# A change to a kernel

A Trainium2 kernel in raw Bass. Each change is traced through the code before it is run; then its result is given, and at the end why.

## The inputs

From the reference program:

~~~python
kernel_name = 'mk_cond_seq_d2_seqx_r2_47a4c6'
~~~

The reference program's inputs, by name, type and shape:

~~~text
x: float32 [8, 512, 512]
cond_2048: float32 [8, 1024]
mask_BxS_ik0: int32 [8, 512]
L0_cond_norm_scale: float32 [512]
L0_cond_norm_bias: float32 [512]
L0_cond_Wq: float32 [512, 512]
L0_cond_bq: float32 [512]
L0_cond_Wk: float32 [512, 512]
L0_cond_bk: float32 [512]
L0_cond_Wv: float32 [512, 512]
L0_cond_bv: float32 [512]
L0_cond_film_emb_W: float32 [1024, 1024]
L0_cond_film_emb_b: float32 [1024]
L0_cond_film_norm_scale: float32 [512]
L0_cond_film_norm_bias: float32 [512]
L0_cond_film_out_W: float32 [512, 512]
L0_cond_film_out_b: float32 [512]
L1_cond_ln1_g: float32 [512]
L1_cond_ln1_b: float32 [512]
L1_cond_Wqkv: float32 [512, 1536]
L1_cond_bqkv: float32 [1536]
L1_cond_Wproj: float32 [512, 512]
L1_cond_bproj: float32 [512]
L1_cond_W_ada: float32 [1024, 1536]
L1_cond_b_ada: float32 [1536]
L1_cond_W_in: float32 [512, 2048]
L1_cond_W_conv: float32 [1024, 1, 4]
L1_cond_b_conv: float32 [1024]
L1_cond_W_x: float32 [1024, 96]
L1_cond_W_dt: float32 [64, 1024]
L1_cond_b_dt: float32 [1024]
L1_cond_A_log: float32 [1024, 16]
L1_cond_D_param: float32 [1024]
L1_cond_W_out: float32 [1024, 512]
L1_cond_ln2_g: float32 [1024]
L1_cond_ln2_b: float32 [1024]
L1_cond_W_full: float32 [1024, 512]
L1_cond_b_full: float32 [512]
~~~

## The kernel

This version passes the check below. Parts that the changes do not touch are left out, as marked.

~~~python
from contextlib import ExitStack
import numpy as np
import concourse.bass as bass
from concourse import mybir
ALU = mybir.AluOpType
ACT = mybir.ActivationFunctionType
F32 = mybir.dt.float32
I32 = mybir.dt.int32
AX = mybir.AxisListType.X
P = 128
B, T, D, E = 8, 512, 512, 1024
TT, DC, EC = T // P, D // P, E // P
H0, DH0 = 16, 32
H1, DH1 = 8, 64
DI, N, RANK, TAPS = 1024, 16, 64, 4
# ... lines 16 to 21 stand in the diff
    ("L0_cond_film_norm_scale", 0, DC), ("L0_cond_film_norm_bias", 0, DC),
    ("L1_cond_ln1_g", 0, DC), ("L1_cond_ln1_b", 0, DC), ("L1_cond_bqkv", 0, 2 * DC),
    ("L1_cond_b_conv", 0, IC), ("L1_cond_b_dt", 0, IC), ("L1_cond_D_param", 0, IC),
# ... lines 25 to 34 left out
        self.eng, self.sem, self.per = eng, sem, per
# ... lines 36 to 43 left out
class Ring:
    def __init__(self, banks, full, emptied, uses):
        assert len(uses) % 2 == 0
        self.banks, self.full, self.emptied, self.uses = banks, full, emptied, uses
# ... lines 48 to 52 left out
    def done(self, b, use):
        i = self.names.index(use)
        mine = [k for k, (_, e) in enumerate(self.uses) if e == self.uses[i][1]]
        return self.emptied[self.uses[i][1]], b * len(mine) + (mine.index(i) + 1)
    def wait_free(self, pe, b, use):
# ... lines 58 to 60 left out
        elif not (isinstance(b, int) and b == 0):
            mine = [k for k, (_, e) in enumerate(self.uses) if e == self.uses[i][1]]
            pe.wait_ge(self.emptied[self.uses[i][1]], b * len(mine) - (len(mine) - 1 - mine.index(len(self.uses) + i)))
def build(nc, a, out):
    ctx = ExitStack()
    with ctx:
        def sem(name, c=ctx):
            return c.enter_context(nc.semaphore(name))
        def sb(name, shape, dt=F32, c=ctx):
            return c.enter_context(nc.sbuf_tensor(name, shape, dt))
        x1_d = nc.dram_tensor("x1_d", (B, T, D), F32, kind="Internal").ap()
        xm_d = nc.dram_tensor("xm_d", (B, P, DC, T), F32, kind="Internal").ap()
        attn_d = nc.dram_tensor("attn_d", (B, T, D), F32, kind="Internal").ap()
        gate_d = nc.dram_tensor("gate_d", (B, D), F32, kind="Internal").ap()
        b_d = nc.dram_tensor("b_d", (B, N, T), F32, kind="Internal").ap()
        bank = [ctx.enter_context(nc.psum_tensor(f"bank{i}", [P, 512], F32)) for i in range(8)]
        ident = sb("ident", [P, P])
# ... lines 78 to 87 left out
def setup(nc, a, bank, ident, cols, bq8, aneg, convw, per_batch, gate_d):
    ctx = ExitStack()
    with ctx:
        def sem(name):
            return ctx.enter_context(nc.semaphore(name))
        def sb(name, shape, dt=F32):
            return ctx.enter_context(nc.sbuf_tensor(name, shape, dt))
# ... lines 95 to 115 left out
        with nc.Block() as block:
            @block.sync
            def _(sp):
# ... lines 119 to 124 left out
                sp.dma_start(film_bias[:], a["L0_cond_film_emb_b"].rearrange("(o n) -> o n", o=1).to_broadcast([B, 2 * D])).then_inc(film_in, 16)
# ... lines 126 to 135 left out
            def _(act):
# ... lines 137 to 139 left out
                act.dma_start(ada_bias[:], a["L1_cond_b_ada"].rearrange("(o n) -> o n", o=1).to_broadcast([B, 3 * D])).then_inc(ada_in, 16)
# ... lines 141 to 145 left out
            def _(pe):
                pe.wait_ge(ident_done, 1)
                pe.wait_ge(vec_in, 16 * len(VECTORS))
                nc.tensor.transpose(bank[0][:, 0:NCOL], vecrows[0:NCOL, :], ident[0:NCOL, 0:NCOL]).then_inc(turned, 1)
                pe.wait_ge(valid_done, 1)
                nc.tensor.transpose(bank[1][:, 0:B * TT], validrows[:], ident[0:B * TT, 0:B * TT]).then_inc(turned, 1)
# ... lines 152 to 170 left out
            def _(dve):
# ... lines 172 to 185 left out
                for j in range(5):
                    rows, bias, k = (film, film_bias, j) if j < 2 else (ada, ada_bias, j - 2)
                    dve.wait_ge(film_in if j < 2 else ada_in, 32)
                    dve.wait_ge(cond_mm, j + 1)
                    nc.vector.tensor_tensor(rows[:, k * D:(k + 1) * D], bank[3 + j][0:B, :], bias[:, k * D:(k + 1) * D],
                                            ALU.add).then_inc(rows_done, 1)
# ... lines 192 to 204 left out
def attend(nc, a, bank, ident, cols, col, bq8, per_batch, x1_d, xm_d, attn_d):
    ctx = ExitStack()
    with ctx:
        def sem(name):
            return ctx.enter_context(nc.semaphore(name))
        def sb(name, shape, dt=F32):
            return ctx.enter_context(nc.sbuf_tensor(name, shape, dt))
# ... lines 212 to 216 left out
        bias = {k: sb(f"bias_{k}", [P, D]) for k in ("q", "v", "film", "v1", "proj")}
# ... lines 218 to 271 left out
        with nc.Block() as block:
            @block.sync
            def _(sp):
# ... lines 275 to 278 left out
                def load(n, x1_stored, x1_normed, masked):
# ... lines 280 to 283 left out
                    sp.dma_start(mask[:], a["mask_BxS_ik0"][bass.ds(n, 1), :].to_broadcast([P, T])).then_inc(mask_in, 16)
# ... lines 285 to 303 left out
            def _(pool):
# ... lines 305 to 311 left out
                with pool.Fori(0, B) as n:
                    pool.wait_ge(t1_done, n * T1)
                    nc.gpsimd.tensor_copy(cur[:], per_batch[:, n, :]).then_inc(cur_done, 1)
                    for t in range(TT):
                        pool.wait_ge(xhat, n * TT + t + 1)
                        nc.gpsimd.tensor_tensor(X[:, t, :], X[:, t, :], bias["film"][:], ALU.add).then_inc(xb_done, 1)
            @block.scalar
            def _(act):
                for k, (name, first) in {"q": ("L0_cond_bq", 0), "v": ("L0_cond_bv", 0), "film": ("L0_cond_film_out_b", 0),
                                         "v1": ("L1_cond_bqkv", 2 * D), "proj": ("L1_cond_bproj", 0)}.items():
                    src = a[name][first:first + D].rearrange("(o n) -> o n", o=1).to_broadcast([P, D])
                    act.dma_start(bias[k][:], src).then_inc(bias_in, 16)
# ... lines 324 to 328 left out
                def l0(n, g):
                    if S_TURN_X <= g < S_TURN_X + DC:
                        c = g - S_TURN_X
                        act.wait_ge(t1_full, n * T1 + T1_X + c + 1)
                        nc.scalar.activation(NT[:, c, :], t1_bank[:], ACT.Identity, scale=col("L0_cond_norm_scale", c),
                                             bias=col("L0_cond_norm_bias", c)).then_inc(t1_done, 1)
                    if S_K + 1 <= g < S_K + 1 + DC:
                        c = g - (S_K + 1)
                        act.wait_ge(kmax, n * DC + c + 1)
                        nc.scalar.activation(KT[:, c, :], KT[:, c, :], ACT.Exp, bias=nkmax[:, c:c + 1],
                                             accum_out=kden[:, c:c + 1]).then_inc(kexp, 1)
                    if S_E <= g < S_E + TT:
# ... lines 341 to 344 left out
                        nc.scalar.activation(H[:, t, :], t1_bank[:], ACT.Identity,
# ... lines 346 to 352 left out
                    if g == S_TURN_Y:
                        for c in range(DC):
# ... lines 355 to 360 stand in the diff
                        if g == S_TURN_X1:
                            act.wait_ge(xm_out, n * 16)
                        for c in range(2 * (g - S_TURN_X1), 2 * (g - S_TURN_X1) + 2):
                            act.wait_ge(t1_full, n * T1 + T1_X1 + c + 1)
# ... lines 365 to 370 stand in the diff
                        act.wait_ge(t2_full, b * T2 + T2_QK + i + 1)
                        if i < DC:
                            nc.scalar.activation(Q2[:, i, :], qk_bank[i % 2][:], ACT.Identity, scale=DH1 ** -0.5,
                                                 bias=bq8[:, i:i + 1]).then_inc(t2_done, 1)
                        else:
                            nc.scalar.activation(K2[:, i - DC, :], qk_bank[i % 2][:], ACT.Identity,
                                                 bias=col("L1_cond_bqkv", i)).then_inc(t2_done, 1)
                    def probabilities(h, t):
# ... lines 379 to 381 left out
                        nc.scalar.activation(PR[:, h % 2, t, :], sc_bank[t % 2][:], ACT.Exp, bias=nsmax[:, h % 2, t:t + 1],
# ... lines 383 to 389 left out
                            if n is not None:
                                l0(n, h * TT + k)
# ... lines 392 to 397 stand in the diff
                    l1(b, b + 1)
                l1(B - 1, None)
            @block.vector
            def _(dve):
                link0, link1 = Link(dve, own0, 3 * 5 + TT + 2), Link(dve, own1, H1)
                def variance(src):
# ... lines 404 to 410 left out
                    nc.vector.tensor_scalar(veps[:], mv[:, :, 1], EPS, None, ALU.add).then_inc(ln_var, 1)
                def norm(n, i, src, dst, ready):
                    dve.wait_ge(ln_r0, n * 3 + i + 1)
                    link0(nc.vector.tensor_tensor(rt[:], rs[:], rs[:], ALU.mult))
                    link0(nc.vector.scalar_tensor_tensor(out=rt[:], in0=rt[:], scalar=-0.5, in1=veps[:], op0=ALU.mult, op1=ALU.mult))
                    link0(nc.vector.scalar_tensor_tensor(out=rs[:], in0=rt[:], scalar=1.5, in1=rs[:], op0=ALU.add, op1=ALU.mult))
                    for t in range(TT):
                        nc.vector.tensor_scalar(dst[:, t, :], src[:, t, :], mv[:, t, 0:1], rs[:, t:t + 1],
                                                ALU.subtract, ALU.mult).then_inc(ready, 1)
# ... lines 420 to 425 left out
                def l0(n, g):
                    if g == S_TURN_X:
                        dve.wait_ge(mask_in, n * 16 + 16)
                        nc.vector.tensor_scalar(mbias[:], mask[:], 1.0, MASKED, ALU.is_equal, ALU.mult).then_inc(mbias_done, 1)
                    if S_K <= g < S_K + DC:
# ... lines 431 to 434 left out
                        nc.vector.scalar_tensor_tensor(out=KT[:, c, :], in0=m1_bank[c % 2][:], scalar=col("L0_cond_bk", c),
                                                       in1=mbias[:], op0=ALU.add, op1=ALU.add).then_inc(m1_done, 1)
                        dve.wait_ge(m1_done, n * M1 + M1_K + c + 1)
                        nc.vector.tensor_reduce(nkmax[:, c:c + 1], KT[:, c, :], AX, ALU.max, negate=True).then_inc(kmax, 1)
                    if S_Q <= g < S_Q + TT:
                        t = g - S_Q
                        dve.wait_ge(m1_full, n * M1 + M1_Q + t + 1)
                        nc.vector.tensor_tensor(Q[:, t, :], m1_bank[t % 2][:], bias["q"][:], ALU.add).then_inc(m1_done, 1)
# ... lines 443 to 445 left out
                        nc.vector.tensor_tensor(heads, heads, qmax[:, t, :].unsqueeze(2).to_broadcast([P, H0, DH0]),
                                                ALU.subtract).then_inc(qsub, 1)
                    if g == S_E - 1:
# ... lines 449 to 452 left out
                        for c in range(DC):
                            nc.vector.tensor_scalar(KT[:, c, :], KT[:, c, :], kr[:, c:c + 1], None, ALU.mult).then_inc(knorm, 1)
                    if S_V <= g < S_V + TT:
                        t = g - S_V
                        dve.wait_ge(m1_full, n * M1 + M1_V + t + 1)
                        nc.vector.tensor_tensor(V[:, t, :], m1_bank[t % 2][:], bias["v"][:], ALU.add).then_inc(m1_done, 1)
                    if g == S_ATT:
                        dve.wait_ge(m1_full, n * M1 + M1_ATT + 1)
                        nc.vector.tensor_tensor(ATT[:], m1_bank[0][:].rearrange("p (c e) -> p c e", e=P), blocks[:],
                                                ALU.mult).then_inc(m1_done, 1)
                        dve.wait_ge(m1_full, n * M1 + M1_SUM + 1)
                        nc.vector.reciprocal(qr[:].rearrange("p t h -> p (t h)"), m1_bank[1][:, 0:TT * H0]).then_inc(m1_done, 1)
                    if S_Y <= g < S_Y + TT // 2:
                        if g == S_Y:
                            dve.wait_ge(m1_done, n * M1 + M1_SUM + 1)
                        for t in range(2 * (g - S_Y), 2 * (g - S_Y) + 2):
                            dve.wait_ge(m1_full, n * M1 + M1_Y + t + 1)
                            nc.vector.tensor_tensor(Q[:, t, :].rearrange("p (h d) -> p h d", d=DH0),
                                                    m1_bank[t % 2][:].rearrange("p (h d) -> p h d", d=DH0),
                                                    qr[:, t, :].unsqueeze(2).to_broadcast([P, H0, DH0]), ALU.mult).then_inc(m1_done, 1)
# ... lines 473 to 477 left out
                    if S_F <= g < S_F + TT:
# ... lines 479 to 482 left out
                        nc.vector.tensor_tensor(X[:, t, :], m1_bank[t % 2][:], X[:, t, :], ALU.add).then_inc(m1_done, 1)
# ... lines 484 to 489 left out
                def l1(b, n):
# ... lines 491 to 493 left out
                    for t in range(TT):
                        dve.wait_ge(o_full, b * O + O_V + t + 1)
                        nc.vector.tensor_tensor(V2[:, t, :], vp_bank[t % 2][:], bias["v1"][:], ALU.add).then_inc(o_done, 1)
# ... lines 497 to 499 left out
                    def head_out(h):
# ... lines 501 to 503 left out
                        nc.vector.tensor_tensor(H2[:, :, h * DH1:(h + 1) * DH1],
                                                o_bank[:, 0:TT * DH1].rearrange("p (t d) -> p t d", d=DH1),
                                                rrec[:, h, :].unsqueeze(2).to_broadcast([P, TT, DH1]), ALU.mult).then_inc(o_done, 1)
# ... lines 507 to 523 left out
                    for t in range(TT):
                        dve.wait_ge(o_full, b * O + O_P + t + 1)
                        nc.vector.tensor_tensor(H2[:, t, :], vp_bank[t % 2][:], bias["proj"][:], ALU.add).then_inc(o_done, 1)
# ... lines 527 to 535 left out
            def _(pe):
# ... lines 537 to 620 left out
                def l1(b, n):
# ... lines 622 to 639 left out
                    for h in range(H1):
                        for k in range(TT):
# ... lines 642 to 645 left out
                            for t in range(TT):
                                last = nc.tensor.transpose(pt_bank[:, t * P:(t + 1) * P], PR[:, h % 2, t, k * P:(k + 1) * P], ident[:])
# ... lines 648 to 671 left out
def mix(nc, a, out, bank, ident, col, aneg, convw, x1_d, xm_d, attn_d, gate_d, b_d):
    ctx = ExitStack()
    with ctx:
        def sem(name):
            return ctx.enter_context(nc.semaphore(name))
        def sb(name, shape, dt=F32):
            return ctx.enter_context(nc.sbuf_tensor(name, shape, dt))
        HC, UC = IC // 2, IC // 4
        UNITS = 2 * N
        TURNED = (N + 1) * TT
        w_io = sb("w_io", [P, DC, 2 * DI])
        w_x = sb("w_x", [P, IC, XD])
        w_dt = sb("w_dt", [RANK, DI])
        w_out = sb("w_out", [P, IC, D])
        w_full = sb("w_full", [P, 2 * DC, D])
        bias_full = sb("bias_full", [P, D])
        gate = sb("gate", [P, D])
        XM = sb("XM2", [P, DC, T])
        U = sb("U", [P, IC, T])
        G = sb("G", [P, IC, T])
        ZS = sb("ZS", [P, HC, T])
        delta = sb("delta", [P, IC, T])
# ... lines 694 to 704 stand in the diff
        mv, rs, rt, veps = sb("mv2", [P, TT, 2]), sb("rs2", [P, TT]), sb("rt2", [P, TT]), sb("veps2", [P, TT])
        spare = sb("spare2", [P, 1])
        win_in, w_in, gate_in, xm_in = sem("win_in"), sem("w2_in"), sem("gate_in"), sem("xm_in")
        attn_in, x1_in, out_done, brep_in = ([sem(f"{k}{i}") for i in range(2)] for k in ("attn_in", "x1_in", "out_done", "brep_in"))
        b_out = sem("b_out")
        conv0, u_done = sem("conv0"), sem("u_done")
# ... lines 711 to 717 stand in the diff
        own_front, own_delta, own_tail = sem("front_dve"), sem("delta_dve"), sem("tail_dve")
        y_bank = bank[0:4]
        S_O, S_NORM, S_CT, S_F, S_OUT, EVERY = 1, 3, 4, 5, 7, 3
# ... lines 721 to 726 stand in the diff
            return min(S_OUT + EVERY * t, N - 1)
        fv = Ring(bank[4:6], sem("fv_full"), {"act": sem("fv_act"), "dve": sem("fv_dve")},
                  [(f"xr{c}", "dve") for c in range(IC)] + [("xd", "dve")] + [(f"dt{c}", "act") for c in range(4)] + [("C", "dve")]
# ... lines 730 to 734 left out
        def first(j):
            return isinstance(j, int) and j == 0
        with nc.Block() as block:
            @block.sync
            def _(sp):
                def load_xm(n):
                    sp.dma_start(XM[:], xm_d[n]).then_inc(xm_in, 16)
                def store_b(n):
                    sp.wait_ge(*fv.done(n, "xd"))
                    sp.dma_start(b_d[n], xdbl[RANK:RANK + N, :]).then_inc(b_out, 16)
                def load_row(j, b, n, new_batch):
                    used = None if first(j) and n < 2 else sp.to_reg(j * UNITS + 2 * n - 2)
# ... lines 747 to 749 left out
                    if used is not None:
                        sp.wait_ge(dbu_done, used)
                    sp.dma_start(brep[:, n % 2, :], b_d[b, n:n + 1, :].to_broadcast([P, T])).then_inc(brep_in[n % 2], 16)
                def load_attn(p, t):
                    sp.dma_start(comb[:, t % 2, D:2 * D], attn_d[p, t * P:(t + 1) * P, :]).then_inc(attn_in[t % 2], 16)
                def tail(p, g):
                    if g == 0:
                        sp.wait_ge(out_ready, p * TT)
                        sp.dma_start(gate[:], gate_d[bass.ds(p, 1), :].to_broadcast([P, D])).then_inc(gate_in, 16)
# ... lines 759 to 770 left out
                def half0(b, p):
                    for g in range(N):
                        load_row(b * 2 + (g + 2) // N, b, (g + 2) % N, False)
                        if p is not None:
                            tail(p, g)
                def half1(b, n):
                    for g in range(N):
                        if g + 2 < N:
                            load_row(b * 2 + 1, b, g + 2, False)
                        elif n is not None:
                            load_row(n * 2, n, g + 2 - N, True)
                        if n is not None and g == max(S_Z1):
                            sp.wait_ge(fv.full, fv.at(b, "z7"))
# ... lines 784 to 798 left out
                for g in range(N):
# ... lines 800 to 802 left out
            @block.gpsimd
            def _(pool):
# ... lines 805 to 820 stand in the diff
                q = 0
                half(0)
# ... lines 823 to 830 left out
            def _(act):
                def decay(j, q, n):
                    if n == 0:
                        act.wait_ge(du_done, j * HC + HC)
                    for s in range(2):
                        if not (first(j) and n == 0):
                            act.wait_ge(scanned, j * UNITS + 2 * n + s - 1)
                        for i in range(UC):
                            c = q * HC + s * UC + i
                            last = nc.scalar.activation(dA[:, s, i, 1:T], delta[:, c, 1:T], ACT.Exp, scale=aneg[:, c, n:n + 1])
                        last.then_inc(dA_done, 1)
                def softplus(n, c):
                    act.wait_ge(fv.full, fv.at(n, f"dt{c}"))
# ... lines 844 to 854 stand in the diff
                        act.wait_ge(g_done, b * IC)
                    else:
                        act.wait_ge(g_done, b * IC + (c - HC + 1))
# ... lines 858 to 867 stand in the diff
                                act.wait_ge(du_done, n * IC)
                                act.wait_ge(acc_done, (n * 2 - 1) * TURNED)
                            if c == HC and not first(n):
                                act.wait_ge(ud_done, n * HC)
                            act.wait_ge(fv.full, fv.at(n, f"xr{c}"))
                            nc.scalar.activation(U[:, c, :], fv.bank(f"xr{c}")[:], ACT.Identity, scale=convw[:, c, TAPS - 1:TAPS],
                                                 bias=col("L1_cond_b_conv", c)).then_inc(conv0, 1)
                    if g in S_DELTA0:
                        softplus(n, S_DELTA0[g])
                def tail(p, g):
                    for t in range(TT):
# ... lines 879 to 883 left out
                        if g == S_CT + EVERY * t:
                            for k in range(2):
                                use = f"c{t}{'ab'[k]}"
                                act.wait_ge(ta.full, ta.at(p, use))
                                for i in range(DC):
                                    c = k * DC + i
                                    last = nc.scalar.activation(G[:, c, t * P:(t + 1) * P], ta.bank(use)[:, i * P:(i + 1) * P], ACT.Identity,
                                                                scale=col("L1_cond_ln2_g", c), bias=col("L1_cond_ln2_b", c))
                                last.then_inc(ta.emptied["act"], 1)
                    for t in range(TT):
# ... lines 894 to 899 stand in the diff
                            decay(b * 2, 0, g + 1)
                        else:
                            decay(b * 2 + 1, 1, 0)
                        if p is not None:
                            tail(p, g)
                        if g in S_DELTA1:
# ... lines 906 to 912 stand in the diff
                        elif n is not None:
                            decay(n * 2, 0, 0)
                        if g == 0:
                            act.wait_ge(ta.full, b * len(ta.uses))
                            for c in range(HC, IC):
# ... lines 918 to 923 stand in the diff
                act.dma_start(w_full[:], a["L1_cond_W_full"].rearrange("(c p) n -> p c n", p=P)).then_inc(w_in, 16)
                act.dma_start(bias_full[:], a["L1_cond_b_full"].rearrange("(o n) -> o n", o=1).to_broadcast([P, D])).then_inc(w_in, 16)
# ... lines 926 to 933 left out
                for g in range(N):
                    tail(B - 1, g)
            @block.vector
            def _(dve):
                link_front = Link(dve, own_front, IC * (TAPS - 2))
                link_delta = Link(dve, own_delta, 3 * IC)
                link_tail = Link(dve, own_tail, 6 * TT)
                def scan(j, n, s):
# ... lines 942 to 948 stand in the diff
                        dve.wait_ge(yt_full, j * TURNED + n * TT + t + 1)
                        if n == 0:
                            nc.vector.tensor_scalar(acc[:, t, :], y_bank[t][:], C[:, t, n:n + 1], None, ALU.mult).then_inc(acc_done, 1)
                        else:
                            nc.vector.scalar_tensor_tensor(out=acc[:, t, :], in0=y_bank[t][:], scalar=C[:, t, n:n + 1], in1=acc[:, t, :],
                                                           op0=ALU.mult, op1=ALU.add).then_inc(acc_done, 1)
                def total(j, b, q):
                    for i in range(HC):
                        dve.wait_ge(yt_full, j * TURNED + N * TT + i + 1)
                        if q == 0:
                            nc.vector.scalar_tensor_tensor(out=G[:, i, :], in0=U[:, i, :], scalar=col("L1_cond_D_param", i),
                                                           in1=y_bank[i][:], op0=ALU.mult, op1=ALU.add).then_inc(acc_done, 1)
                        else:
                            dve.wait_ge(ud_done, b * HC + i + 1)
                            nc.vector.tensor_tensor(G[:, HC + i, :], y_bank[i][:], G[:, HC + i, :], ALU.add).then_inc(acc_done, 1)
                def gated(j, b, q):
                    for i in range(HC):
                        c = q * HC + i
                        dve.wait_ge(acc_done, j * TURNED + N * TT + i + 1)
                        dve.wait_ge(*fv.done(b, f"z{c}"))
# ... lines 969 to 980 stand in the diff
                        link_front.begin(n)
                        link_delta.begin(n)
                    for c in S_XR.get(g, ()):
                        dve.wait_ge(conv0, n * IC + c + 1)
                        for k in range(TAPS - 1):
                            lag = TAPS - 1 - k
                            y = U[:, c, lag:T]
                            last = nc.vector.scalar_tensor_tensor(out=y, in0=fv.bank(f"xr{c}")[:, 0:T - lag], scalar=convw[:, c, k:k + 1],
                                                                  in1=y, op0=ALU.mult, op1=ALU.add)
                            if k < TAPS - 2:
                                link_front(last)
                        last.then_inc(fv.emptied["dve"], 1)
                    if g == S_XD:
                        dve.wait_ge(fv.full, fv.at(n, "xd"))
                        dve.wait_ge(b_out, n * 16)
                        nc.vector.tensor_copy(xdbl[:], fv.bank("xd")[0:XD, :]).then_inc(fv.emptied["dve"], 1)
                    if g - 1 in S_DELTA0:
                        finish_delta(n, S_DELTA0[g - 1])
                def copy_C(b):
                    dve.wait_ge(fv.full, fv.at(b, "C"))
                    nc.vector.tensor_copy(C[:], fv.bank("C")[:, 0:TT * XD].rearrange("p (t x) -> p t x", x=XD)[:, :, RANK + N:XD]).then_inc(
                        fv.emptied["dve"], 1)
                    dve.wait_ge(*fv.done(b, "C"))
                def tail(p, g):
# ... lines 1005 to 1007 left out
                    for t in range(TT):
                        tile = comb[:, t % 2, :]
                        if g == S_O + 1 + EVERY * t:
                            dve.wait_ge(ta.full, ta.at(p, f"o{t}"))
                            dve.wait_ge(out_done[t % 2], (p * (TT // 2) + t // 2) * 16)
                            nc.vector.tensor_copy(tile[:, 0:D], ta.bank(f"o{t}")[:]).then_inc(ta.emptied["dve"], 1)
# ... lines 1014 to 1019 left out
                            nc.vector.tensor_scalar(veps[:, t:t + 1], mv[:, t, 1:2], EPS, None, ALU.add).then_inc(ln_var, 1)
                        if g == S_NORM + EVERY * t:
                            r, x, v = rs[:, t:t + 1], rt[:, t:t + 1], veps[:, t:t + 1]
                            dve.wait_ge(ln_r0, p * TT + t + 1)
                            link_tail(nc.vector.tensor_tensor(x, r, r, ALU.mult))
                            link_tail(nc.vector.scalar_tensor_tensor(out=x, in0=x, scalar=-0.5, in1=v, op0=ALU.mult, op1=ALU.mult))
                            link_tail(nc.vector.scalar_tensor_tensor(out=r, in0=x, scalar=1.5, in1=r, op0=ALU.add, op1=ALU.mult))
                            nc.vector.tensor_scalar(tile, tile, mv[:, t, 0:1], r, ALU.subtract, ALU.mult).then_inc(chat, 1)
                        if g == S_F + 1 + EVERY * t:
                            dve.wait_ge(ta.full, ta.at(p, f"f{t}"))
                            nc.vector.tensor_tensor(tile[:, 0:D], ta.bank(f"f{t}")[:], bias_full[:], ALU.add).then_inc(ta.emptied["dve"], 1)
                    for t in range(TT):
                        if g == s_out(t):
                            tile = comb[:, t % 2, :]
                            dve.wait_ge(silu_done, p * TT + t + 1)
                            link_tail(nc.vector.tensor_tensor(tile[:, 0:D], tile[:, 0:D], gate[:], ALU.mult))
                            dve.wait_ge(x1_in[t % 2], (p * (TT // 2) + t // 2) * 16 + 16)
                            nc.vector.tensor_tensor(tile[:, 0:D], tile[:, 0:D], tile[:, D:2 * D], ALU.add).then_inc(out_ready, 1)
                            if t == TT - 1:
                                link_tail.end()
                def half0(b, p):
                    if p is not None:
# ... lines 1042 to 1053 stand in the diff
                            tail(p, g)
                        if g == min(S_DELTA1):
                            link_delta.begin(b, 3 * HC)
                        if g - 1 in S_DELTA1:
                            finish_delta(b, S_DELTA1[g - 1])
                    link_delta.end()
# ... lines 1060 to 1071 stand in the diff
                            front(n, g)
                for s in range(2):
                    nc.vector.memset(dA[:, s, :, 0:1], 0.0).then_inc(zeroed, 1)
# ... lines 1075 to 1087 left out
                for g in range(N):
                    tail(B - 1, g)
            @block.tensor
            def _(pe):
                def product(dst, lhs, rhs, chunks, of):
                    for c in chunks:
# ... lines 1094 to 1111 stand in the diff
                        for t in range(TT):
                            last = nc.tensor.transpose(y_bank[i][:, t * P:(t + 1) * P], acc[:, t, i * P:(i + 1) * P], ident[:])
                        last.then_inc(yt_full, 1)
                def z(b, c):
                    fv.wait_free(pe, b, f"z{c}")
                    product(fv.bank(f"z{c}")[:], lambda k: w_io[:, k, DI + c * P:DI + (c + 1) * P], lambda k: XM[:, k, :],
                            range(DC), DC).then_inc(fv.full, 1)
                def dt(n, c):
                    fv.wait_free(pe, n, f"dt{c}")
                    nc.tensor.matmul(fv.bank(f"dt{c}")[:], w_dt[:, c * P:(c + 1) * P], xdbl[0:RANK, :], start=True, stop=True).then_inc(fv.full, 1)
                def turn_C(b):
                    fv.wait_free(pe, b, "C")
                    for t in range(TT):
                        last = nc.tensor.transpose(fv.bank("C")[:, t * XD:(t + 1) * XD], xdbl[:, t * P:(t + 1) * P], ident[0:XD, 0:XD])
                    last.then_inc(fv.full, 1)
                def front(n, g):
                    for c in S_XR.get(g, ()):
                        if c == 0:
                            pe.wait_ge(xm_in, n * 16 + 16)
                        fv.wait_free(pe, n, f"xr{c}")
                        product(fv.bank(f"xr{c}")[:], lambda k: w_io[:, k, c * P:(c + 1) * P], lambda k: XM[:, k, :],
                                range(DC), DC).then_inc(fv.full, 1)
                    if g == S_XD:
                        pe.wait_ge(u_done, (n + 1) * IC)
                        fv.wait_free(pe, n, "xd")
                        product(fv.bank("xd")[0:XD, :], lambda k: w_x[:, k, :], lambda k: U[:, k, :], range(IC), IC).then_inc(fv.full, 1)
                    if g in S_DELTA0:
                        if S_DELTA0[g] == 0:
                            pe.wait_ge(*fv.done(n, "xd"))
                        dt(n, S_DELTA0[g])
                def tail(p, g):
                    for t in range(TT):
                        if g == S_CT + EVERY * t:
                            pe.wait_ge(chat, p * TT + t + 1)
                            for k in range(2):
                                use = f"c{t}{'ab'[k]}"
                                ta.wait_free(pe, p, use)
                                for i in range(DC):
                                    c = k * DC + i
                                    last = nc.tensor.transpose(ta.bank(use)[:, i * P:(i + 1) * P], comb[:, t % 2, c * P:(c + 1) * P], ident[:])
# ... lines 1152 to 1217 left out
~~~

## The check

Each version is built for the chip and then run in the instruction-level simulator with its race detector on. The run must end, and the outputs must be finite and agree with the reference within bounds. A version can fail by a data race, a semaphore race, a deadlock, NaN or inf, wrong values, a read of memory that it has not written, or a refusal by the build. The simulator fills memory that was never written with NaN and refuses most reads of bytes that still belong to an earlier tile.

## Change 1, to the kernel above

~~~diff
--- before.py
+++ after.py
@@ -16,6 +16,7 @@
 IC = DI // P
 XD = RANK + 2 * N
 EPS = 1e-5
+EXP_AND_LN = "natural_log_exp_and_others"
 MASKED = -float(2 ** 100)
 VECTORS = [
     ("L0_cond_norm_scale", 0, DC), ("L0_cond_norm_bias", 0, DC), ("L0_cond_bk", 0, DC),
@@ -355,6 +356,7 @@
                             act.wait_ge(t1_full, n * T1 + T1_Y + c + 1)
                             nc.scalar.activation(NT[:, c, :], t1_bank[:], ACT.Silu, scale=cur[:, FILM_A + c:FILM_A + c + 1],
                                                  bias=cur[:, FILM_B + c:FILM_B + c + 1]).then_inc(t1_done, 1)
+                        act.preload_act_table_set(EXP_AND_LN)
                     if g == S_NORM_X1 + 1:
                         inv_std(n, 2)
                     if S_TURN_X1 <= g < S_TURN_X1 + DC // 2:
@@ -365,6 +367,7 @@
                             nc.scalar.activation(XM[:, c, :], t1_bank[:], ACT.Identity, scale=cur[:, LN1_A + c:LN1_A + c + 1],
                                                  bias=cur[:, LN1_B + c:LN1_B + c + 1]).then_inc(t1_done, 1)
                 def l1(b, n):
+                    act.preload_act_table_set(EXP_AND_LN)
                     for i in range(2 * DC):
                         if i == DC and n is not None:
                             inv_std(n, 0)
@@ -392,6 +395,7 @@
                     for c in range(DC):
                         act.wait_ge(t2_full, b * T2 + T2_O + c + 1)
                         nc.scalar.activation(Q2[:, c, :], t2_bank[:], ACT.Identity).then_inc(t2_done, 1)
+                act.preload_act_table_set(EXP_AND_LN)
                 inv_std(0, 0)
                 l0_alone(l0, 0)
                 with act.Fori(0, B - 1) as b:
@@ -694,11 +698,10 @@
         DU = sb("DU", [P, IC, T])
         brep = sb("brep", [P, 2, T])
         dA = sb("dA", [P, 2, UC, T])
-        HS = sb("HS", [P, 2, UC, T])
+        HS = sb("HS", [P, 2, HC, T])
         acc = sb("acc", [P, TT, HC * P])
         comb = sb("comb", [P, 2, 2 * D])
-        e_abs, relu = sb("e_abs", [P, T]), sb("relu", [P, T])
-        w1, lnw = sb("w1", [P, T]), sb("lnw", [P, T])
+        e_abs, lnw = sb("e_abs", [P, T]), sb("lnw", [P, T])
         xdbl = sb("xdbl", [XD, T])
         C = sb("C", [P, TT, N])
         stats = sb("stats2", [P, TT, 2, 6])
@@ -711,7 +714,6 @@
         sp_abs, sp_exp, sp_w, sp_ln, du_done = sem("sp_abs"), sem("sp_exp"), sem("sp_w"), sem("sp_ln"), sem("du_done")
         zeroed, ud_done, g_done = sem("zeroed"), sem("ud_done"), sem("g_done")
         dA_done, scanned, dbu_done = sem("dA_done"), sem("scanned"), sem("dbu_done")
-        turned0 = sem("turned0")
         yt_full, acc_done = sem("yt_full"), sem("acc_done")
         ln_var, ln_ln, ln_r0, chat = sem("ln2_var"), sem("ln2_ln"), sem("ln2_r0"), sem("chat")
         silu_done, out_ready = sem("silu2_done"), sem("out_ready")
@@ -721,6 +723,7 @@
         S_DELTA1 = {3: 4, 6: 5, 9: 6, 12: 7}
         S_Z0, S_Z1 = {3: (0, 1), 13: (2, 3)}, {1: (4, 5), 2: (6, 7)}
         S_XR, S_XD = {4: (0, 1), 5: (2, 3), 6: (4, 5), 7: (6, 7)}, 9
+        S_SILU_U = {6: (0, 1, 2, 3), 8: (4, 5, 6, 7)}
         S_DELTA0 = {10: 0, 11: 1, 12: 2, 13: 3}
         FRONT = range(min(S_XR), max(S_DELTA0) + 2)
         def s_out(t):
@@ -805,16 +808,16 @@
                 def half(j):
                     for n in range(N):
                         for s in range(2):
-                            if s == 0 and not (first(j) and n == 0):
-                                pool.wait_ge(turned0, j * N + n)
-                            if s == 1 and not (first(j) and n == 0):
-                                pool.wait_ge(yt_full, j * TURNED + n * TT if n else j * TURNED - TT)
+                            if n >= 2:
+                                pool.wait_ge(yt_full, j * TURNED + (n - 1) * TT)
+                            elif not first(j):
+                                pool.wait_ge(yt_full, j * TURNED - HC - (1 - n) * TT)
                             if n == 0:
                                 pool.wait_ge(du_done, j * HC + HC)
                             if s == 0:
                                 pool.wait_ge(brep_in[n % 2], (j * (N // 2) + n // 2) * 16 + 16)
                             c = chunk(j, s)
-                            nc.gpsimd.tensor_tensor(HS[:, s], DU[:, c:c + UC, :], brep[:, n % 2, :].unsqueeze(1).to_broadcast([P, UC, T]),
+                            nc.gpsimd.tensor_tensor(HS[:, n % 2, s * UC:(s + 1) * UC], DU[:, c:c + UC, :], brep[:, n % 2, :].unsqueeze(1).to_broadcast([P, UC, T]),
                                                     ALU.mult).then_inc(dbu_done, 1)
                 def chunk(j, s):
                     return q * HC + s * UC
@@ -844,11 +847,16 @@
                     act.wait_ge(du_done, n * IC + c)
                     x, b_dt = fv.bank(f"dt{c}"), col("L1_cond_b_dt", c)
                     nc.scalar.activation(e_abs[:], x[:], ACT.Abs, bias=b_dt).then_inc(sp_abs, 1)
-                    nc.scalar.activation(relu[:], x[:], ACT.Relu, bias=b_dt).then_inc(fv.emptied["act"], 1)
+                    halves = 2 * n - 1 if c < HC else 2 * n
+                    if not first(n):
+                        act.wait_ge(dA_done, halves * UNITS)
+                    nc.scalar.activation(delta[:, c, :], x[:], ACT.Relu, bias=b_dt).then_inc(fv.emptied["act"], 1)
                     act.wait_ge(sp_abs, n * IC + c + 1)
                     nc.scalar.activation(e_abs[:], e_abs[:], ACT.Exp, scale=-1.0).then_inc(sp_exp, 1)
                     act.wait_ge(sp_exp, n * IC + c + 1)
-                    nc.scalar.activation(w1[:], e_abs[:], ACT.Identity, bias=1.0).then_inc(sp_w, 1)
+                    if not first(n):
+                        act.wait_ge(dbu_done, halves * UNITS)
+                    nc.scalar.activation(DU[:, c, :], e_abs[:], ACT.Identity, bias=1.0).then_inc(sp_w, 1)
                     nc.scalar.activation(lnw[:], e_abs[:], ACT.Ln, bias=1.0).then_inc(sp_ln, 1)
                 def silu_z(b, c):
                     if c < HC:
@@ -858,10 +866,11 @@
                     act.wait_ge(fv.full, fv.at(b, f"z{c}"))
                     nc.scalar.activation(ZS[:, c % HC, :], fv.bank(f"z{c}")[:], ACT.Silu).then_inc(fv.emptied["act"], 1)
                 def front(n, g):
-                    if g - 1 in S_XR:
-                        for c in S_XR[g - 1]:
+                    if g in S_SILU_U:
+                        for c in S_SILU_U[g]:
                             act.wait_ge(*fv.done(n, f"xr{c}"))
                             nc.scalar.activation(U[:, c, :], U[:, c, :], ACT.Silu).then_inc(u_done, 1)
+                        act.preload_act_table_set(EXP_AND_LN)
                     if g in S_XR:
                         for c in S_XR[g]:
                             if c == 0 and not first(n):
@@ -894,6 +903,8 @@
                         if g == s_out(t):
                             act.wait_ge(*ta.done(p, f"f{t}"))
                             nc.scalar.activation(comb[:, t % 2, 0:D], comb[:, t % 2, 0:D], ACT.Silu).then_inc(silu_done, 1)
+                            if g not in S_Z0:
+                                act.preload_act_table_set(EXP_AND_LN)
                 def half0(b, p):
                     for g in range(N):
                         if g + 1 < N:
@@ -906,7 +917,10 @@
                             softplus(b, S_DELTA1[g])
                         for c in S_Z0.get(g, ()):
                             silu_z(b, c)
+                        if g in S_Z0:
+                            act.preload_act_table_set(EXP_AND_LN)
                 def half1(b, n):
+                    act.preload_act_table_set(EXP_AND_LN)
                     for g in range(N):
                         if g + 1 < N:
                             decay(b * 2 + 1, 1, g + 1)
@@ -918,6 +932,8 @@
                                 nc.scalar.activation(G[:, c, :], U[:, c, :], ACT.Identity, scale=col("L1_cond_D_param", c)).then_inc(ud_done, 1)
                         for c in S_Z1.get(g, ()):
                             silu_z(b, c)
+                        if g in S_Z1:
+                            act.preload_act_table_set(EXP_AND_LN)
                         if n is not None:
                             front(n, g)
                 act.dma_start(w_out[:], a["L1_cond_W_out"].rearrange("(c p) n -> p c n", p=P)).then_inc(w_in, 16)
@@ -942,7 +958,7 @@
                     u = j * UNITS + 2 * n + s
                     dve.wait_ge(dA_done, u + 1)
                     dve.wait_ge(dbu_done, u + 1)
-                    h = HS[:, s].rearrange("p i t -> p (i t)")
+                    h = HS[:, n % 2, s * UC:(s + 1) * UC].rearrange("p i t -> p (i t)")
                     nc.vector.tensor_tensor_scan(h, dA[:, s].rearrange("p i t -> p (i t)"), h, 0.0, ALU.mult, ALU.add).then_inc(scanned, 1)
                 def add(j, n):
                     for t in range(TT):
@@ -969,12 +985,12 @@
                         nc.vector.tensor_tensor(G[:, c, :], G[:, c, :], ZS[:, i, :], ALU.mult).then_inc(g_done, 1)
                 def finish_delta(n, c):
                     dve.wait_ge(sp_w, n * IC + c + 1)
-                    link_delta(nc.vector.scalar_tensor_tensor(out=w1[:], in0=w1[:], scalar=1.0, in1=e_abs[:],
+                    link_delta(nc.vector.scalar_tensor_tensor(out=DU[:, c, :], in0=DU[:, c, :], scalar=1.0, in1=e_abs[:],
                                                               op0=ALU.subtract, op1=ALU.subtract))
                     dve.wait_ge(sp_ln, n * IC + c + 1)
-                    link_delta(nc.vector.tensor_tensor(lnw[:], lnw[:], w1[:], ALU.subtract))
+                    link_delta(nc.vector.tensor_tensor(lnw[:], lnw[:], DU[:, c, :], ALU.subtract))
                     dve.wait_ge(*fv.done(n, f"dt{c}"))
-                    link_delta(nc.vector.tensor_tensor(delta[:, c, :], lnw[:], relu[:], ALU.add))
+                    link_delta(nc.vector.tensor_tensor(delta[:, c, :], lnw[:], delta[:, c, :], ALU.add))
                     nc.vector.tensor_tensor(DU[:, c, :], delta[:, c, :], U[:, c, :], ALU.mult).then_inc(du_done, 1)
                 def front(n, g):
                     if g == min(S_XR):
@@ -1042,12 +1058,12 @@
                         total(b * 2 - 1, p, 1)
                     copy_C(b)
                     for g in range(N):
-                        add(b * 2, g)
                         for s in range(2):
                             if g + 1 < N:
                                 scan(b * 2, g + 1, s)
                             else:
                                 scan(b * 2 + 1, 0, s)
+                        add(b * 2, g)
                         if p is not None:
                             if g == 0:
                                 gated(b * 2 - 1, p, 1)
@@ -1060,12 +1076,12 @@
                 def half1(b, n):
                     total(b * 2, b, 0)
                     for g in range(N):
-                        add(b * 2 + 1, g)
                         for s in range(2):
                             if g + 1 < N:
                                 scan(b * 2 + 1, g + 1, s)
                             elif n is not None:
                                 scan(n * 2, 0, s)
+                        add(b * 2 + 1, g)
                         if g == 0:
                             gated(b * 2, b, 0)
                         if n is not None:
@@ -1094,18 +1110,15 @@
                         last = nc.tensor.matmul(dst, lhs(c), rhs(c), start=(c == 0), stop=(c == of - 1))
                     return last
                 def turn(j, n):
-                    for s in range(2):
-                        pe.wait_ge(scanned, j * UNITS + 2 * n + s + 1)
-                        if s == 0 and not (first(j) and n == 0):
-                            pe.wait_ge(acc_done, j * TURNED + n * TT)
-                        for t in range(TT):
-                            for i in range(UC):
-                                k = s * UC + i
-                                last = nc.tensor.transpose(y_bank[t][:, k * P:(k + 1) * P], HS[:, s, i, t * P:(t + 1) * P], ident[:])
-                            if s == 1:
-                                last.then_inc(yt_full, 1)
-                            elif t == TT - 1:
-                                last.then_inc(turned0, 1)
+                    pe.wait_ge(scanned, j * UNITS + 2 * n + 2)
+                    for t in range(TT):
+                        if n:
+                            pe.wait_ge(acc_done, j * TURNED + (n - 1) * TT + t + 1)
+                        elif not first(j):
+                            pe.wait_ge(acc_done, j * TURNED - HC + t + 1)
+                        for i in range(HC):
+                            last = nc.tensor.transpose(y_bank[t][:, i * P:(i + 1) * P], HS[:, n % 2, i, t * P:(t + 1) * P], ident[:])
+                        last.then_inc(yt_full, 1)
                 def total(j):
                     pe.wait_ge(acc_done, j * TURNED + N * TT)
                     for i in range(HC):
~~~

### Trace

1. Hunks in order.
   - `EXP_AND_LN` names a table set. Attend gains `preload_act_table_set` calls on ACT.
   - `HS` goes from [P,2,UC,T] to [P,2,HC,T]. `relu`, `w1` and semaphore `turned0` go.
   - `S_SILU_U` is new.
   - Pool `half`: new `yt_full` waits, and slot `n % 2` of `HS`.
   - ACT `softplus`: relu goes into `delta[:, c]`, 1+e into `DU[:, c]`, with waits on `dA_done` and `dbu_done`.
   - ACT `front`: Silu of `U` is grouped at g=6 and 8. More preloads follow in tail, half0 and half1.
   - DVE `scan`: new `HS` slice. `finish_delta` works in `DU` and `delta`. In half0/half1, `add` moves after the scans.
   - PE `turn`: one wait on `scanned`, one `acc_done` wait per bank t, all four blocks per t, `yt_full` +4.

2. Space. Mix, in bytes: w_io 32768, w_x 3072 (XD 96), w_dt 4096, w_out 16384, w_full 16384, bias_full and gate 4096, XM 8192, U and G 32768, ZS 8192, delta and DU 32768, brep 4096, dA 8192, HS 16384, acc 8192, comb 8192, e_abs and lnw 4096, xdbl 2048, C 256, stats 192, small ones 84. The sum is 210452. `HS` adds 8192 and the removed pair returns 4096. The Trainium skill's SBUF page gives about 208 KiB, leaving about 2,400. Persistent: ident 512, aneg 512, convw 128, bq8 16, columns at most 512 (at most 128 vectors fit one transpose), and per_batch, whose printed indices suggest 16 columns by 8, 512. That is 2192, total 212644, margin about 200. Lines 78 to 87 are left out, so the sum is not closed exactly. The printed part fits, narrowly.

3. Pool against PE on `HS`. `TURNED` = 17*4 = 68; each `turn` adds 4 to `yt_full` and `total` adds 4.
   - Half j, n=2: waits j*68+4, so turn(j,0) is complete; it was the last reader of slot 0.
   - n=9: waits j*68+32, eight turns, so turn(j,7) is done. n=15: j*68+56, turn(j,13) done.
   - n=0, j>0: j*68-4-4 = (j-1)*68+60, fifteen turns, so turn(j-1,14) is done, slot 0.
   - n=1: j*68-4, sixteen turns, turn(j-1,15) done, slot 1.
   - j=0, n=0 and 1: neither slot was used.

   PE increments come from its own transposes, and the TensorE page says matmuls complete in program order. The slots close.

4. Scan on `HS`. Does the Pool write race the in-place scan? Scan waits `dbu_done` u+1, with Pool producing 32 per half in the order 2n+s, the same u. An earlier scan of the slot is ordered by turn's wait `scanned` ≥ j*32+2n+2 before its `yt_full`. The slice `HS[:, n % 2, s*UC:(s+1)*UC]` is 2*512 contiguous elements, so its rearrange merges. Column 0 of `dA` is still zeroed. `dA` is still indexed by s, with ACT waiting `scanned` ≥ 2n+s-1, so its reuse is intact.

5. PSUM banks. turn(j,n) into `y_bank[t]` waits `acc_done` ≥ j*68+(n-1)*4+t+1, add(n-1) of tile t, the last reader of that bank. For n=0, j>0: j*68-4+t+1 is the read of `y_bank[t]` by total(j-1), where i=t. PE writing bank t+1 while DVE reads bank t touches different banks. add waits `yt_full` j*68+4n+t+1, incremented after the last block of bank t. The banks close.

6. `acc`. add(j,0) overwrites `acc` after `yt_full` j*68+1, which comes after total(j-1) raised it to j*68. PE completes in order, so the transposes reading `acc` are over. The DVE total waits on `yt_full` as before.

7. Does moving `add` after the scans deadlock? DVE at g issues scan(g+1), then add(g). Scan(g+1) needs Pool(g+1), which needs turn(g-1). That turn needs scan(g-1) and add(g-2), both issued in earlier DVE iterations. For g=15, scan(j+1,0) needs turn(j,14), which needs add(j,13), issued. Its `du_done` wait (j+1)*4+4 needs the deltas: DELTA1 is finished at g=13, DELTA0 at g=14. At the next half's g=0, scan(j+1,1) needs turn(j,15), which needs add(j,14), issued. turn(j+1,0) needs total(j), issued by DVE before that scan. The old Pool wait for s=1 demanded turn(g); the new one asks less. Part of PE's outer loop is left out, but none of these dependencies reaches a DVE instruction that is still behind the waiting one.

8. `delta` as relu scratch. c<HC in front(n), n=b+1: `halves` = 2b+1, `dA_done` ≥ (2b+1)*32, so half 2b, the last decay reader of chunks 0 to 3, is complete. c≥HC in half0(b): `halves` = 2b, so half 2b-1, the reader of 4 to 7, is complete. Both counts are already issued earlier on ACT, so there is no self-block. DVE's prior use of the column is covered by `du_done` ≥ n*IC+c. For n=0 no earlier data exists.

9. `DU` as w1 scratch. `dbu_done` ≥ halves*32 covers Pool's reads of the same chunks. Meanwhile Pool reads the other four: half1 reads 4 to 7 while DELTA0 writes 0 to 3; half0 reads 0 to 3 while DELTA1 writes 4 to 7. Pool never waits on these columns until `du_done`, raised after the final product.

10. `finish_delta`. DU = (DU-1)-e_abs after `sp_w`; link; lnw = lnw-DU after `sp_ln`; link; delta = lnw+delta after `fv.done(dt)`, which ACT raises with the relu; link; DU = delta*U. Three links match `3 * IC`. The arithmetic equals the old form, and same-index in-place updates are safe elementwise. `e_abs` and `lnw` are rewritten only after `du_done`.

11. Silu grouping. Does ACT at g=6 wait for something behind it? It needs xr0 to xr3, convolved by DVE at g=4 and 5. DVE g=5 needs decay(6), issued by ACT at g=5. At g=8 xr4 to xr7 are needed, done at DVE g=6 and 7; decay(8) was issued at ACT g=7. PE at g=9 waits `u_done` (n+1)*8, and both groups give 8. The bank release is by DVE, not by Silu, so the fv ring is unaffected. g=6 and 8 lie inside `FRONT` 4 to 14.

12. Table preloads. The ScalarE page lists `natural_log_exp_and_others` with exp and ln and says relu, copy, identity and abs are in every set. Silu is not promised there. The page says a compiler pass places a load before each activation needing one, so a Silu after a preload is still served. The preloads touch no tile or semaphore. The Trainium skill does not say what the builder's call accepts, so a small doubt stays.

13. Weighing. No fault was found in the printed lines. The riskiest new access is the ACT write to `DU[:, c, :]` beside Pool's reads, closed by `act.wait_ge(dbu_done, halves * UNITS)`. The two-deep `HS` is closed by `pool.wait_ge(yt_full, j * TURNED + (n - 1) * TT)`. The remaining risk is the few hundred bytes of space. The forecast is a pass.

Verdict before the run: it passes the check (chance of passing: 84 in 100).

### Result

The version passed the check.

## Why change 1 passed

A near version failed with a data race:

~~~text
PsumBankConflict: PSUM bank conflict (core 0): DVE READ(bank0) and the earlier PE WRITE(bank0) both use PSUM bank 0, partitions 0-31, and nothing orders them: the earlier instruction is PE instruction #4598 and engine DVE is only synchronized with PE instructions through #4596.
Prior Instruction I-8668 :  PE Matmult out=[dt.float32@bank0_set+384:[[512, 128], [1, 128]]] in=[dt.float32@ident_set:[[128, 128], [1, 128]], dt.float32@HS_set+640:[[2048, 128], [1, 128]]] start_tensor_calc=True stop_tensor_calc=True is_transpose=True tile_size=(128, 128) tile_position=(0, 0)  update:S[yt_full]++1
[cut]
~~~

From that version to this one (the hunks that bear on the fault; 8 others are left out):

~~~diff
--- before.py
+++ after.py
@@ -721,6 +720,4 @@
         own_front, own_delta, own_tail = sem("front_dve"), sem("delta_dve"), sem("tail_dve")
         y_bank = bank[0:4]
-        def y(s, t):
-            return y_bank[2 * s + t // 2][:, t % 2 * UC * P:(t % 2 + 1) * UC * P]
         S_O, S_NORM, S_CT, S_F, S_OUT, EVERY = 1, 3, 4, 5, 7, 3
         S_DELTA1 = {3: 4, 6: 5, 9: 6, 12: 7}
@@ -957,18 +959,17 @@
                     dve.wait_ge(dA_done, u + 1)
                     dve.wait_ge(dbu_done, u + 1)
-                    h = HS[:, s].rearrange("p i t -> p (i t)")
+                    h = HS[:, n % 2, s * UC:(s + 1) * UC].rearrange("p i t -> p (i t)")
                     nc.vector.tensor_tensor_scan(h, dA[:, s].rearrange("p i t -> p (i t)"), h, 0.0, ALU.mult, ALU.add).then_inc(scanned, 1)
-                def add(j, n, s):
-                    for t in range(TT):
-                        dve.wait_ge(yt_full, j * TURNED + (2 * n + s) * TT + t + 1)
-                        sums = acc[:, t, s * UC * P:(s + 1) * UC * P]
+                def add(j, n):
+                    for t in range(TT):
+                        dve.wait_ge(yt_full, j * TURNED + n * TT + t + 1)
                         if n == 0:
-                            nc.vector.tensor_scalar(sums, y(s, t), C[:, t, n:n + 1], None, ALU.mult).then_inc(acc_done, 1)
+                            nc.vector.tensor_scalar(acc[:, t, :], y_bank[t][:], C[:, t, n:n + 1], None, ALU.mult).then_inc(acc_done, 1)
                         else:
-                            nc.vector.scalar_tensor_tensor(out=sums, in0=y(s, t), scalar=C[:, t, n:n + 1], in1=sums,
+                            nc.vector.scalar_tensor_tensor(out=acc[:, t, :], in0=y_bank[t][:], scalar=C[:, t, n:n + 1], in1=acc[:, t, :],
                                                            op0=ALU.mult, op1=ALU.add).then_inc(acc_done, 1)
                 def total(j, b, q):
                     for i in range(HC):
-                        dve.wait_ge(yt_full, j * TURNED + UNITS * TT + i + 1)
+                        dve.wait_ge(yt_full, j * TURNED + N * TT + i + 1)
                         if q == 0:
                             nc.vector.scalar_tensor_tensor(out=G[:, i, :], in0=U[:, i, :], scalar=col("L1_cond_D_param", i),
@@ -1112,16 +1111,15 @@
                     return last
                 def turn(j, n):
-                    for s in range(2):
-                        pe.wait_ge(scanned, j * UNITS + 2 * n + s + 1)
+                    pe.wait_ge(scanned, j * UNITS + 2 * n + 2)
+                    for t in range(TT):
                         if n:
-                            pe.wait_ge(acc_done, j * TURNED + (2 * n + s - 1) * TT)
+                            pe.wait_ge(acc_done, j * TURNED + (n - 1) * TT + t + 1)
                         elif not first(j):
-                            pe.wait_ge(acc_done, j * TURNED)
-                        for t in range(TT):
-                            for i in range(UC):
-                                last = nc.tensor.transpose(y(s, t)[:, i * P:(i + 1) * P], HS[:, s, i, t * P:(t + 1) * P], ident[:])
-                            last.then_inc(yt_full, 1)
+                            pe.wait_ge(acc_done, j * TURNED - HC + t + 1)
+                        for i in range(HC):
+                            last = nc.tensor.transpose(y_bank[t][:, i * P:(i + 1) * P], HS[:, n % 2, i, t * P:(t + 1) * P], ident[:])
+                        last.then_inc(yt_full, 1)
                 def total(j):
-                    pe.wait_ge(acc_done, j * TURNED + UNITS * TT)
+                    pe.wait_ge(acc_done, j * TURNED + N * TT)
                     for i in range(HC):
                         for t in range(TT):
~~~

The easiest place to break is PSUM: PE turns the scanned tiles while DVE is already adding earlier ones. The rule is stated by the PSUM page and by the message: two engines may not use one bank and quadrant at once, even at disjoint columns.

The near version put two tiles in one bank, through `y_bank[2 * s + t // 2]` with column halves chosen by `t % 2`, but raised `yt_full` after each tile. For s=0, DVE was released by tile 0's increment (#4596) and read bank0. PE was then writing tile 1 into the same bank: #4598 is the block at `bank0_set+384` (256 + 128), read from `HS_set+640` (512 + 128), so s=0, t=1, i=1.

Here each t has its own bank. `last.then_inc(yt_full, 1)` follows all four blocks of `y_bank[t]`, and DVE waits for `j * TURNED + n * TT + t + 1`. PE's next writes go to another bank. It returns to bank t only after `pe.wait_ge(acc_done, j * TURNED + (n - 1) * TT + t + 1)`, or at n=0 of a later half after `j * TURNED - HC + t + 1`, total's read of that bank. PE's own `total` waits for all 64 adds of the half.

On a chip. No chip run of this version is shown, and a pass in the simulator leaves that open.

The trace in hindsight. The forecast was right. Step 5 decided it: it names the bank's last reader, the `acc_done` count for n>0 and n=0, and places the next PE write in a different bank, which is exactly what the near version lacked. It leaves out PE's `total`, whose wait on `N * TT` closes it. The final step ranks the `DU` write as riskiest, while the near run failed in PSUM. The space sum in step 2 recounts to 210452 and leaves about 2,400; it rested on left-out lines for the persistent tensors, and the accepted build settles that. The result also settles step 12's doubt over `preload_act_table_set` and step 7's doubt over PE's unprinted outer loop.

To carry over. When PSUM tiles are repacked and each tile has its own completion increment, check that no later PE write lands in the bank that the increment releases to DVE until PE has waited for DVE's read of it; disjoint columns of one bank are not enough.
